# A change to a kernel

A Trainium2 kernel in raw Bass. Each change is traced through the code before it is run; then its result is given, and at the end why.

## The inputs

From the reference program:

~~~python
kernel_name = 'mk_xattn_ffn_d4_seqx_r4_4601e8'
~~~

The reference program's inputs, by name, type and shape:

~~~text
x: float32 [8, 512, 256]
ctx_1024: float32 [8, 512, 256]
mask_BxS2_if0: int32 [8, 512]
mask_Bx1x1xS2_bf1: bool [8, 1, 1, 512]
L0_xattn_Wk: float32 [256, 256]
L0_xattn_bk: float32 [256]
L0_xattn_Wv: float32 [256, 256]
L0_xattn_bv: float32 [256]
L0_xattn_Wq: float32 [256, 256]
L0_xattn_bq: float32 [256]
L0_xattn_Woff: float32 [80, 256]
L0_xattn_boff: float32 [80]
L0_xattn_Wo: float32 [256, 256]
L0_xattn_bo: float32 [256]
L0_ffn_router_w: float32 [256, 14]
L0_ffn_w1: float32 [14, 256, 512]
L0_ffn_b1: float32 [14, 512]
L0_ffn_w2: float32 [14, 512, 256]
L0_ffn_b2: float32 [14, 256]
L1_xattn_Wq: float32 [256, 256]
L1_xattn_bq: float32 [256]
L1_xattn_Wk: float32 [256, 256]
L1_xattn_bk: float32 [256]
L1_xattn_Wv: float32 [256, 256]
L1_xattn_bv: float32 [256]
L1_xattn_Wo: float32 [256, 256]
L1_xattn_bo: float32 [256]
L1_ffn_w1: float32 [1024, 256]
L1_ffn_b1: float32 [1024]
L1_ffn_w2: float32 [256, 1024]
L1_ffn_b2: float32 [256]
L2_xattn_W_Q: float32 [256, 1024]
L2_xattn_W_K: float32 [256, 1024]
L2_xattn_W_V: float32 [256, 1024]
L2_xattn_W_O: float32 [1024, 256]
L2_ffn_W_r: float32 [256, 256]
L2_ffn_W_k: float32 [256, 256]
L2_ffn_W_v: float32 [256, 256]
L2_ffn_mu_r: float32 [256]
L2_ffn_mu_k: float32 [256]
L3_xattn_Wq: float32 [256, 256]
L3_xattn_bq: float32 [256]
L3_xattn_Wk: float32 [256, 256]
L3_xattn_bk: float32 [256]
L3_xattn_Wv: float32 [256, 256]
L3_xattn_bv: float32 [256]
L3_xattn_Wo: float32 [256, 256]
L3_xattn_bo: float32 [256]
L3_ffn_g1: float32 [256]
L3_ffn_w_qkv: float32 [256, 768]
L3_ffn_w_o: float32 [256, 256]
L3_ffn_g2: float32 [256]
L3_ffn_w_router: float32 [256, 8]
L3_ffn_w1: float32 [8, 256, 512]
L3_ffn_w2: float32 [8, 512, 256]
~~~

## The kernel

This version passes the check below. Parts that the changes do not touch are left out, as marked.

~~~python
from contextlib import ExitStack
import concourse.bass as bass
from concourse import mybir
F32 = mybir.dt.float32
BF16 = mybir.dt.bfloat16
I32 = mybir.dt.int32
U32 = mybir.dt.uint32
ACT = mybir.ActivationFunctionType
ALU = mybir.AluOpType
AX_X = mybir.AxisListType.X
P = 128
B, S, D = 8, 512, 256
QT = S // P
TILES = B * QT
DK = D // P
H = 16
SLOT = 32
LN_EPS = 1e-5
RMS_EPS = 1e-6
NEG = -1e30
# ... lines 21 to 26 left out
        self.nc, self.ctx, self.dram = nc, ctx, dram
        self.n = 0
        def sb(name, shape, dt=F32):
            return ctx.enter_context(nc.sbuf_tensor(name, shape, dt))
        self.x = sb("x_res", [P, TILES, D])
        self.nT = sb("normed_T", [P, DK, B * S])
        self.ctxT = sb("ctx_T", [P, DK, B * S])
        self.ident = sb("ident", [P, P])
        self.ones = sb("ones", [P, P])
        self.eps = sb("eps", [P, 2])
        self.stage_sems = []
    def sem(self, name):
        self.n += 1
        self.stage_sems.append(self.nc.alloc_semaphore(name=f"{name}_{self.n}"))
        return self.stage_sems[-1]
    def end_stage(self):
        self.nc.clear_and_free_semaphores(self.stage_sems)
        self.nc.all_engine_barrier()
        self.stage_sems = []
def batch_cols(b):
    return bass.ds(b * S, S)
# ... lines 48 to 51 left out
        def _(sp):
            sp.dma_start(C.x[:], C.dram["x"].rearrange("b (t p) d -> p (b t) d", p=P)).then_inc(loaded, 16)
            sp.dma_start(C.ctxT[:], C.dram["ctx_T"].rearrange("(k p) t -> p k t", p=P)).then_inc(loaded, 16)
            sp.wait_ge(loaded, 32)
        @block.gpsimd
        def _(pool):
            nc.gpsimd.memset(C.ones[:], 1.0).then_inc(memset_done, 1)
            nc.gpsimd.memset(C.eps[:, 0:1], LN_EPS).then_inc(made, 1)
            nc.gpsimd.memset(C.eps[:, 1:2], RMS_EPS).then_inc(made, 1)
            pool.wait_ge(memset_done, 1)
            nc.gpsimd.affine_select(out=C.ident[:], in_=C.ones[:], compare_op=ALU.is_equal, fill=0.0, base=0,
                                    pattern=[[-1, P]], channel_multiplier=1).then_inc(made, 1)
    C.end_stage()
def norm_stage(nc, C, keep=None, gain=None, layer=True, src=None):
    src = C.x if src is None else src
    uid = C.n
    with ExitStack() as ctx:
        def sb(name, shape, dt=F32):
            return ctx.enter_context(nc.sbuf_tensor(f"{name}_{uid}", shape, dt))
# ... lines 71 to 77 left out
        turned = [ctx.enter_context(nc.psum_tensor(f"turned{i}_{uid}", [P, S], F32)) for i in range(2 * DK)]
# ... lines 79 to 84 left out
                def _(sp):
                    sp.dma_start(gain_row[:], gain.partition_broadcast(P)).then_inc(gain_loaded, 16)
# ... lines 87 to 136 left out
            def _(pe):
                with pe.Fori(0, B // 2) as pair:
                    for u in range(2):
                        b = pair * 2 + u
                        pe.wait_ge(normed_ready, b + 1)
                        pe.wait_ge(copied, pair * 2)
                        for k in range(DK):
                            for t in range(QT):
                                ins = nc.tensor.transpose(turned[2 * u + k][:, t * P:(t + 1) * P],
                                                          normed[:, u, t, k * P:(k + 1) * P], C.ident[:])
                        ins.then_inc(turned_ready, 1)
# ... lines 148 to 166 left out
        def _(sp):
            sp.dma_start(C.dram["out"].rearrange("b (t p) d -> p (b t) d", p=P), C.x[:]).then_inc(stored, 16)
            sp.wait_ge(stored, 16)
def attention_stage(nc, C, w, hd, cross=True, causal=False, rope=False, biased=False, masked=False, res=None):
    res = C.x if res is None else res
    uid = C.n
# ... lines 173 to 175 left out
    U = HG * QT
    VC = HG * hd
    KO = H * hd // P
    scale = float(hd) ** -0.5
    kvT = C.ctxT if cross else C.nT
    with ExitStack() as ctx:
        def sb(name, shape, dt=F32):
            return ctx.enter_context(nc.sbuf_tensor(f"{name}_{uid}", shape, dt))
        def psum(name, n):
            return [ctx.enter_context(nc.psum_tensor(f"{name}{i}_{uid}", [P, 512], F32)) for i in range(n)]
# ... lines 186 to 189 left out
        wo = sb("w_o", [P, KO, D])
# ... lines 191 to 193 left out
        kv_chunk = sb("kv_chunk", [P, DK, S])
        probs = [sb(f"probs{i}", [P, S]) for i in range(3)]
        probsT = [sb(f"probsT{i}", [P, S]) for i in range(2)]
        neg_max = sb("neg_max", [P, 4])
        sums = [sb(f"sums{u}", [P, U]) for u in range(2)]
        recip = sb("recip", [P, U])
        heads = sb("heads_out", [P, QT, H * hd])
        headsT = sb("heads_out_T", [P, KO, S])
        added = sb("added", [P, D])
        if rope:
            cos, sin = sb("cos", [P, S]), sb("sin", [P, S])
            turn_a, turn_b = sb("turn_a", [P, S]), sb("turn_b", [P, S])
        if biased:
            bq, bk = sb("b_q", [P, G]), sb("b_k", [P, G])
            bv, bo = sb("b_v", [P, H * hd]), sb("b_o", [P, D])
        if masked:
            mask_in = sb("mask_in", [1, B * S], mybir.dt.uint8)
            mask = sb("mask_bias", [1, B * S])
            mask_slot = sb("mask_slot", [1, P])
        if causal:
            future = sb("future", [P, P])
        ps_proj, ps_s, ps_t, ps_o = psum("ps_proj", 2), psum("ps_scores", 2), psum("ps_turned", 2), psum("ps_out", 2)
        weights, prepared = C.sem("weights"), C.sem("prepared")
        kv_staged, w_staged, projected = C.sem("kv_staged"), C.sem("w_staged"), C.sem("projected")
        q_ready, v_ready = C.sem("q_ready"), C.sem("v_ready")
        scored, maxed, exp_done = C.sem("scored"), C.sem("maxed"), C.sem("exp_done")
        turned, copied, summed = C.sem("turned"), C.sem("copied"), C.sem("summed")
        normalised, headsT_turned, headsT_copied = C.sem("normalised"), C.sem("headsT_turned"), C.sem("headsT_copied")
        out_ready, out_taken = C.sem("out_ready"), C.sem("out_taken")
        loads = [(w_all[m], w[m].rearrange("(c p) n -> p c n", p=P)) for m in names]
# ... lines 224 to 233 left out
        def keys(t):
            return (t + 1) * P if causal else S
# ... lines 236 to 239 left out
            def _(sp):
                for to, of in loads:
                    sp.dma_start(to[:], of).then_inc(weights, 16)
            @block.gpsimd
            def _(pool):
                pool.wait_ge(weights, 16 * len(loads))
                with pool.Fori(0, B) as b:
                    pool.wait_ge(projected, b * G)
                    nc.gpsimd.tensor_copy(kv_chunk[:], kvT[:, :, batch_cols(b)]).then_inc(kv_staged, 1)
                    with pool.Fori(0, G // 2) as pair:
                        for u in range(2):
                            g = pair * 2 + u
                            pool.wait_ge(projected, b * G + pair * 2)
                            for m in names:
                                nc.gpsimd.tensor_copy(w_g[m][u][:], w_all[m][:, :, bass.ds(g * P, P)]) \
                                    .then_inc(w_staged, 1)
# ... lines 256 to 427 left out
def stage_tensors(nc, ctx, uid):
    def sb(name, shape, dt=F32):
        return ctx.enter_context(nc.sbuf_tensor(f"{name}_{uid}", shape, dt))
    def psum(name, n, dt=F32):
        return [ctx.enter_context(nc.psum_tensor(f"{name}{i}_{uid}", [P, 2048 // mybir.dt.size(dt)], dt)) for i in range(n)]
    return sb, psum
def channel_mix_stage(nc, C, w):
    with ExitStack() as ctx:
        sb, psum = stage_tensors(nc, ctx, C.n)
        wr, wk, wv = (sb(n, [P, DK, D]) for n in ("w_r", "w_k", "w_v"))
        mu, rest = sb("mu", [P, 2, DK]), sb("one_less_mu", [P, 2, DK])
# ... lines 439 to 442 left out
        ps_k, ps_o = psum("ps_k", 2 * DK), psum("ps_rv", QT)
        weights, mixed_ready, k_ready = C.sem("weights"), C.sem("mixed_ready"), C.sem("k_ready")
        k_acted, out_ready, gate_ready, out_taken = C.sem("k_acted"), C.sem("out_ready"), C.sem("gate_ready"), C.sem("out_taken")
        with nc.Block() as block:
            @block.sync
            def _(sp):
                for to, of in ((wr, w["r"]), (wk, w["k"]), (wv, w["v"])):
                    sp.dma_start(to[:], of.rearrange("(c p) n -> p c n", p=P)).then_inc(weights, 16)
                sp.dma_start(mu[:], w["mu"]).then_inc(weights, 16)
# ... lines 452 to 509 left out
            def _(act):
                with act.Fori(0, B // 2) as pair:
                    for u in range(2):
                        b = pair * 2 + u
                        for t in range(QT):
                            act.wait_ge(out_ready, b * QT + t + 1)
                            if t >= 2:
                                act.wait_ge(out_taken, b * QT + t - 1)
                            else:
                                act.wait_ge(out_taken, b * QT)
                            nc.scalar.activation(gate[:, t % 2, :], ps_o[t][:, :D], ACT.Sigmoid).then_inc(gate_ready, 1)
    C.end_stage()
def router_stage(nc, C, w, experts, share, capacity=None, add=None):
    E, N = experts, TILES * experts
    BITS = 30
    with ExitStack() as ctx:
        sb, psum = stage_tensors(nc, ctx, C.n)
# ... lines 527 to 539 left out
            before, zeros = sb("before", [P, E, TILES]), sb("zeros", [P, TILES])
            lower = sb("lower", [P, P])
        ps_l, ps_t, ps_c, ps_e = psum("ps_logits", 2), psum("ps_turned", 2), psum("ps_counts", 1), psum("ps_equal", 2)
        weights, logitsT_ready, logitsT_copied = C.sem("weights"), C.sem("logitsT_ready"), C.sem("logitsT_copied")
        turned, taken, less_max, exp_ready = C.sem("turned"), C.sem("taken"), C.sem("less_max"), C.sem("exp_ready")
        counts_ready, counted, zeroed = C.sem("counts_ready"), C.sem("counted"), C.sem("zeroed")
        loads = [(wr, w["router"].rearrange("(c p) e -> p c e", p=P)), (first, w["first"].partition_broadcast(P))]
# ... lines 547 to 554 left out
            def _(sp):
                for to, of in loads:
                    sp.dma_start(to[:], of).then_inc(weights, 16)
            @block.gpsimd
            def _(pool):
                nc.gpsimd.memset(logitsT[:], 0.0).then_inc(zeroed, 1)
            @block.scalar
            def _(act):
                act.wait_ge(zeroed, 1)
                with act.Fori(0, B // 2) as pair:
                    for u in range(2):
                        b = pair * 2 + u
                        act.wait_ge(logitsT_ready, b + 1)
                        nc.scalar.activation(logitsT[:E, u, :], ps_l[u][:E, :], ACT.Copy).then_inc(logitsT_copied, 1)
                act.wait_ge(less_max, 1)
                nc.scalar.activation(probs[:], probs[:], ACT.Exp).then_inc(exp_ready, 1)
# ... lines 571 to 686 left out
def experts_stage(nc, C, w1, w2, experts, share, func, b1=None, b2=None):
    E, FK = experts, FFN // P
    with ExitStack() as ctx:
        sb, psum = stage_tensors(nc, ctx, C.n)
# ... lines 691 to 695 left out
            biased = sb("biased", [P, 2, D])
        ps_h, ps_y = psum("ps_hidden", FK), psum("ps_out", QT)
        loaded = [C.sem(f"expert_loaded{u}") for u in range(2)]
        hid_ready, hid_acted, out_ready, out_taken = C.sem("hid_ready"), C.sem("hid_acted"), C.sem("out_ready"), C.sem("out_taken")
# ... lines 700 to 702 left out
            def _(sp):
                with sp.Fori(0, E // 2) as pair:
                    for u in range(2):
                        e = pair * 2 + u
                        sp.wait_ge(out_taken, pair * (2 * B * QT))
                        sp.dma_start(w1_e[u][:], w1[e].rearrange("(c p) f -> p c f", p=P)).then_inc(loaded[u], 16)
                        sp.dma_start(w2_e[u][:], w2[e].rearrange("(c p) n -> p c n", p=P)).then_inc(loaded[u], 16)
                        if b1 is not None:
                            sp.dma_start(b1_e[u][:], b1[e]).then_inc(loaded[u], 16)
                            sp.dma_start(b2_e[u][:], b2[e].partition_broadcast(P)).then_inc(loaded[u], 16)
# ... lines 713 to 770 left out
def quantised_stage(nc, C, w):
    F = 1024
    FK = F // P
    with ExitStack() as ctx:
        sb, psum = stage_tensors(nc, ctx, C.n)
# ... lines 776 to 791 left out
        ident16 = sb("ident16", [P, P], BF16)
# ... lines 793 to 799 left out
        ps_h, ps_o = psum("ps_hidden", 4), psum("ps_out", 2)
# ... lines 801 to 805 left out
        hq_ready, out_ready, out_taken = C.sem("hq_ready"), C.sem("out_ready"), C.sem("out_taken")
# ... lines 807 to 811 left out
        def bias(dve, b, scale, inv, tmp):
# ... lines 813 to 820 left out
        with nc.Block() as block:
            @block.sync
            def _(sp):
                sp.dma_start(w1[:], w["w1"].rearrange("(c p) d -> p c d", p=P)).then_inc(loaded, 16)
                sp.dma_start(w2[:], w["w2"].rearrange("(c p) f -> p c f", p=P)).then_inc(loaded, 16)
                sp.dma_start(b1[:], w["b1"]).then_inc(loaded, 16)
                sp.dma_start(b2[:], w["b2"]).then_inc(loaded, 16)
            @block.gpsimd
            def _(pool):
                for i in range(2):
                    pool.wait_ge(top_ready, i + 1)
                    nc.gpsimd.partition_all_reduce(top_all[:, i:i + 1], top[:], P, bass.bass_isa.ReduceOp.max) \
                        .then_inc(top_reduced, 1)
            @block.vector
            def _(dve):
# ... lines 836 to 894 left out
                with dve.Fori(0, B // 2) as pair:
                    for u in range(2):
# ... lines 897 to 902 left out
                        for t in range(QT):
# ... lines 904 to 908 left out
                            x_tile = C.x[:, b * QT + t, :]
# ... lines 910 to 912 left out
            def _(act):
# ... lines 914 to 922 left out
                for c in range(DK):
                    with act.Fori(0, B // 2) as pair:
                        for u in range(2):
                            b = pair * 2 + u
                            act.wait_ge(n_ready, pair * 2 + c * B)
                            nc.scalar.activation(relu_n[:, u, :], C.nT[:, c, batch_cols(b)], ACT.Relu,
                                                 scale=r_in[:, 0:1]).then_inc(relu_ready, 1)
                act.wait_ge(scales_ready, 1)
                with act.Fori(0, B) as b:
                    for f in range(FK):
# ... lines 933 to 937 left out
                        nc.scalar.activation(relu_h[:, f % 2, :], ps_h[f % 4][:], ACT.Relu, scale=q_scale[:, f:f + 1],
                                             bias=q_bias[:, f:f + 1]).then_inc(relu2_ready, 1)
# ... lines 940 to 993 left out
def deformable_stage(nc, C, w):
    HD, ROWS = D // H, S + 1
    N = H * NK
    HALF = H // 2
    NH = HALF * NK
    PAIR = 4 * HD
    with ExitStack() as ctx:
        sb, psum = stage_tensors(nc, ctx, C.n)
        table = [nc.dram_tensor(f"kv_table{u}", [H * ROWS, PAIR], F32, kind="Internal").ap() for u in range(2)]
        wkv, wq, wo = sb("w_kv", [P, DK, 2 * D]), sb("w_q", [P, DK, D]), sb("w_o", [P, DK, D])
        woff = sb("w_off", [P, DK, N])
        bkv, bq, bo = sb("b_kv", [P, 2 * D]), sb("b_q", [P, D]), sb("b_o", [P, D])
        bq_col, boff = sb("b_q_col", [P, DK]), sb("b_off", [P, N])
        shift, row = sb("shift", [P, N]), sb("row", [P, N])
        mask_in, unmasked = sb("mask_in", [P, B, QT], I32), sb("unmasked", [P, B, QT])
        places = sb("places", [P, QT])
        length, inv_length, neg_length = sb("length", [P, B]), sb("inv_length", [P, B]), sb("neg_length", [P, B])
        n_chunk, kv_chunk = sb("n_chunk", [P, DK, S]), sb("kv_chunk", [P, DK, S])
# ... lines 1012 to 1023 left out
        zeros = sb("zeros", [H, PAIR])
        heads, headsT = sb("heads_out", [P, QT, D]), sb("heads_out_T", [P, DK, S])
        added = sb("added", [P, D])
        ps_kv, ps_q, ps_qT = psum("ps_kv", 2), psum("ps_q", 2), psum("ps_qT", 2)
        ps_off, ps_o = psum("ps_off", 1), psum("ps_out", 1)
# ... lines 1029 to 1040 left out
        out_ready, out_taken = C.sem("out_ready"), C.sem("out_taken")
        loads = [(wkv, w["wkv"].rearrange("(c p) n -> p c n", p=P)), (wq, w["wq"].rearrange("(c p) n -> p c n", p=P)),
# ... lines 1043 to 1049 left out
        with nc.Block() as block:
            @block.sync
            def _(sp):
# ... lines 1053 to 1059 left out
                with sp.Fori(0, B // 2) as pair:
                    for u in range(2):
                        b = pair * 2 + u
                        sp.wait_ge(kv_taken, (b + 1) * QT)
                        for t in range(QT):
                            for ahead in range(2):
                                sp.dma_start(table_of(u, ahead)[t * P:(t + 1) * P],
                                             kv[u][:, t, :].rearrange("p (h c) -> p h c", h=H)).then_inc(table_written[u], 16)
                sp.wait_ge(table_written[0], B // 2 * 32 * QT)
                sp.wait_ge(table_written[1], B // 2 * 32 * QT)
            @block.gpsimd
            def _(pool):
                nc.gpsimd.memset(zeros[:], 0.0).then_inc(zeroed, 1)
                nc.gpsimd.iota(places[:], [[P, QT]], base=0, channel_multiplier=1,
                               allow_small_or_imprecise_dtypes=True).then_inc(places_ready, 1)
                with pool.Fori(0, B // 2) as pair:
                    for u in range(2):
                        with pool.Fori(0, QT // 2) as tpair:
                            for v in range(2):
# ... lines 1079 to 1081 left out
                                for half in range(2):
                                    pool.wait_ge(got_used[half], tile)
                                    pool.wait_ge(borders, 64)
                                    pool.sem_inc(gathers_begun, 1)
# ... lines 1086 to 1092 left out
            def _(act):
                act.wait_ge(loaded, 16 * len(loads))
                with act.Fori(0, B) as b:
# ... lines 1096 to 1104 left out
                    for half in range(2 * QT):
                        act.wait_ge(shifted, b * (2 * QT) + half + 1)
                        nc.scalar.activation(score[:], score[:], ACT.Exp).then_inc(exp_ready, 1)
            @block.tensor
            def _(pe):
                pe.wait_ge(loaded, 16 * len(loads))
                pe.wait_ge(parts_ready, 1)
                nc.tensor.matmul(ps_off[0][:, :B], C.ones[:], length[:], start=True, stop=True).then_inc(length_ready, 1)
                pe.wait_ge(parts_ready, 2)
                with pe.Fori(0, B) as b:
# ... lines 1115 to 1148 left out
                    for t in range(QT):
# ... lines 1150 to 1154 left out
                        ins.then_inc(out_ready, 1)
            @block.vector
            def _(dve):
                dve.wait_ge(loaded, 16 * len(loads))
# ... lines 1159 to 1169 left out
                with dve.Fori(0, B // 2) as pair:
                    for u in range(2):
                        b = pair * 2 + u
                        now = bass.ds(b, 1)
                        dve.wait_ge(table_written[u], pair * (32 * QT))
                        for t in range(QT):
# ... lines 1176 to 1178 left out
                            nc.vector.tensor_tensor(q[u][:, t, :], ps_q[t % 2][:, :D], bq[:], ALU.add).then_inc(q_taken, 1)
# ... lines 1180 to 1217 left out
                        for t in range(QT):
                            tile = b * QT + t
                            for half in range(2):
                                own = slice(half * NH, (half + 1) * NH)
                                dve.wait_ge(gathered[half], (tile + 1) * (16 * NH))
                                pairs = got[half][:]
                                by = lambda m: m[u][:, t, own].unsqueeze(2).broadcast_to([P, NH, 2 * HD])
# ... lines 1225 to 1258 left out
                        dve.sem_inc(sampled, 1)
                        for c in range(DK):
                            dve.wait_ge(headsT_turned, b * DK + c + 1)
                            nc.vector.tensor_copy(headsT[:, c, :], ps_qT[c][:]).then_inc(headsT_copied, 1)
                        for t in range(QT):
                            dve.wait_ge(out_ready, b * QT + t + 1)
                            nc.vector.tensor_tensor(added[:], ps_o[0][:, :D], bo[:], ALU.add).then_inc(out_taken, 1)
                            dve.drain()
                            x_tile = C.x[:, b * QT + t, :]
# ... lines 1268 to 1273 stand in the diff
        share = ctx.enter_context(nc.sbuf_tensor("share", [P, TILES, E0], F32))
        share0, share3 = share, share[:, :, :E3]
        y = C.ctxT[:].rearrange("p c (t d) -> p (c t) d", d=D)
        def cross(l, hd, **more):
            norm_stage(nc, C)
            w = {n: d[f"{l}_w{n}"] for n in "qkvo"}
# ... lines 1280 to 1287 stand in the diff
            experts_stage(nc, C, d["L0_w1"], d["L0_w2"], E0, share0, ACT.Gelu, d["L0_b1"], d["L0_b2"])
        def ffn1():
            norm_stage(nc, C)
            quantised_stage(nc, C, dict(w1=d["L1_w1"], w2=d["L1_w2"], b1=d["L1_b1"], b2=d["L1_b2"]))
        def ffn2():
            norm_stage(nc, C)
# ... lines 1294 to 1301 stand in the diff
            experts_stage(nc, C, d["L3_w1"], d["L3_w2"], E3, share3, ACT.Relu)
        load_stage(nc, C)
        steps = {
            "L0x": lambda: (norm_stage(nc, C), deformable_stage(nc, C, {n: d[f"L0_{n}"] for n in (
                "wkv", "bkv", "wq", "bq", "bq_col", "woff", "boff", "shift", "wo", "bo", "mask", "row")})),
# ... lines 1307 to 1309 left out
            "L2x": lambda: cross("L2", 64),
            "L2f": ffn2,
            "L3x": lambda: cross("L3", 16, biased=True, masked=True),
            "L3f": ffn3,
        }
# ... lines 1315 to 1343 stand in the diff
    o["L0_bq_col"] = a["L0_xattn_bq"].reshape(DK, P).T
    o["L0_woff"], o["L0_boff"] = a["L0_xattn_Woff"].T, a["L0_xattn_boff"]
    o["L0_wo"], o["L0_bo"] = a["L0_xattn_Wo"].T, a["L0_xattn_bo"]
    o["L0_mask"] = a["mask_BxS2_if0"].reshape(B, QT, P).transpose(2, 0, 1)
    o["L0_shift"] = np.tile(np.arange(-NK // 2, NK + -NK // 2, dtype=np.float32), H)
# ... lines 1349 to 1352 left out
    o["L1_w1"], o["L1_w2"] = a["L1_ffn_w1"], a["L1_ffn_w2"]
    o["L1_b1"], o["L1_b2"] = a["L1_ffn_b1"].reshape(-1, P).T, a["L1_ffn_b2"].reshape(-1, P).T
    o["L2_wr"], o["L2_wk2"], o["L2_wv2"] = (a[f"L2_ffn_W_{n}"].T for n in "rkv")
    o["L2_mu"] = np.stack([a[f"L2_ffn_mu_{n}"].reshape(DK, P).T for n in "rk"], axis=1)
# ... lines 1357 to 1374 stand in the diff
def kernel(**inputs):
    import numpy as np
    import concourse.bacc as bacc
    from concourse.bass_utils import run_bass_kernel_spmd
# ... lines 1379 to 1384 left out
~~~

## The check

Each version is built for the chip and then run in the instruction-level simulator with its race detector on. The run must end, and the outputs must be finite and agree with the reference within bounds. A version can fail by a data race, a semaphore race, a deadlock, NaN or inf, wrong values, a read of memory that it has not written, or a refusal by the build. The simulator fills memory that was never written with NaN and refuses most reads of bytes that still belong to an earlier tile.

## Change 1, to the kernel above

~~~diff
--- before.py
+++ after.py
@@ -1268,6 +1268,393 @@
                             nc.vector.tensor_tensor(x_tile, x_tile, added[:], ALU.add)
                             dve.drain()
     C.end_stage()
+def stacked_attention_stage(nc, C, w, cross=True, causal=False, rope=False, biased=False, masked=False, res=None):
+    res = C.x if res is None else res
+    uid = C.n
+    HD = D // H
+    HH, HQ = H // DK, H // DK // 2
+    U = HQ * QT
+    Q_PARTS, K_PARTS = (0, 0, 1, 1, 0, 2), (0, 1, 0, 1, 2, 0)
+    MAX_ROW = 6 * HD + int(masked)
+    ROWS = MAX_ROW + 3
+    VW = HD + 1
+    scale = float(HD) ** -0.5
+    kvT = C.ctxT if cross else C.nT
+    USES0, USES1 = (3, 2) if rope else (2, 1)
+    STACKS = 12 * HQ + int(masked)
+    with ExitStack() as ctx:
+        sb, psum = stage_tensors(nc, ctx, uid)
+        names = ["q", "k", "v"] + (["q_swap", "k_swap"] if rope else [])
+        W = {m: sb(f"w_{m}", [P, DK, D]) for m in names}
+        wo = sb("w_o", [P, DK, D])
+        kv_chunk = sb("kv_chunk", [P, DK, S])
+        full = {m: sb(f"{m}_full", [P, S]) for m in "qk"}
+        rest = sb("rest", [P, S])
+        parts = {m: [sb(f"{m}_parts{c}", [P, 3, S], BF16) for c in range(DK)] for m in "qk"}
+        stack = {m: [sb(f"{m}_stack{c}", [P, HH, S], BF16) for c in range(DK)] for m in "qk"}
+        v = [sb(f"v{c}", [P, QT, HH, VW]) for c in range(DK)]
+        neg_max = [sb(f"neg_max{x}", [P, P]) for x in range(2)]
+        max_rest = sb("max_rest", [U, P])
+        max_parts = [sb(f"max_parts{x}", [U, 3, P], BF16) for x in range(2)]
+        exps = [sb(f"exps{i}", [P, QT, S]) for i in range(2)]
+        recip = sb("recip", [P, HQ, QT])
+        heads, headsT = sb("heads_out", [P, QT, D]), sb("heads_out_T", [P, DK, S])
+        added = sb("added", [P, D])
+        if rope:
+            cos, sin = sb("cos", [P, S]), sb("sin", [P, S])
+            turn_a, turn_b = sb("turn_a", [P, S]), sb("turn_b", [P, S])
+        if biased:
+            bq, bk = sb("b_q", [P, DK]), sb("b_k", [P, DK])
+            bv, bo = sb("b_v", [P, D]), sb("b_o", [P, D])
+        if masked:
+            mask_in = sb("mask_in", [1, B * S], mybir.dt.uint8)
+            mask = sb("mask_bias", [1, B * S], BF16)
+        if causal:
+            future = sb("future", [P, 2, P])
+            future16, ident16 = sb("future16", [P, 2, P], BF16), sb("ident16", [P, P], BF16)
+        ps_p, ps_s, ps_t = psum("ps_proj", 2), psum("ps_scores", 2), psum("ps_scores_T", 2)
+        ps_m, ps_o = psum("ps_max", 1)[0], psum("ps_out", 1)[0]
+        weights, prepared, cleared = C.sem("weights"), C.sem("prepared"), C.sem("cleared")
+        kv_staged = C.sem("kv_staged")
+        q_projected, k_projected, v_projected = C.sem("q_projected"), C.sem("k_projected"), C.sem("v_projected")
+        taken0, taken1, v_ready = C.sem("bank0_taken"), C.sem("bank1_taken"), C.sem("v_ready")
+        full_ready, q_split, k_split = C.sem("full_ready"), C.sem("q_split"), C.sem("k_split")
+        stacked = [C.sem(f"stacked{x}") for x in range(2)]
+        scored, maxed, max_turned, max_split = C.sem("scored"), C.sem("maxed"), C.sem("max_turned"), C.sem("max_split")
+        max_stacked = [C.sem(f"max_stacked{x}") for x in range(2)]
+        scored_T, exp_done, roped = C.sem("scored_T"), C.sem("exp_done"), C.sem("roped")
+        summed, normalised = C.sem("summed"), C.sem("normalised")
+        turned, headsT_ready, out_ready = C.sem("turned"), C.sem("headsT_ready"), C.sem("out_ready")
+        loads = [(W[m], w[m].rearrange("(c p) n -> p c n", p=P)) for m in names]
+        loads += [(wo, w["o"].rearrange("(c p) n -> p c n", p=P))]
+        if rope:
+            loads += [(cos, w["cos"]), (sin, w["sin"])]
+        if biased:
+            loads += [(bq, w["bq"]), (bk, w["bk"]),
+                      (bv, w["bv"].partition_broadcast(P)), (bo, w["bo"].partition_broadcast(P))]
+        if masked:
+            loads += [(mask_in, w["mask"])]
+        if causal:
+            loads += [(future, w["future"])]
+        def keys(t):
+            return (t + 1) * P if causal else S
+        def first_query(t):
+            return t * P if causal else 0
+        def steps(eng, project, values, quad, output):
+            for c in range(DK):
+                project(0, c, USES0 * c, USES1 * c)
+                values(0, c, USES0 * c)
+            quad(None, (0, 0))
+            quad(None, (0, 1))
+            def batch(b, last):
+                more = 0 if last else 1
+                per0, per1 = DK * USES0 + 3, DK * USES1 + 3
+                at0, at1 = DK * USES0 + b * per0, DK * USES1 + b * per1
+                for c in range(DK):
+                    if more:
+                        project(b + 1, c, at0 + c * USES0, at1 + c * USES1)
+                    for x in range(2):
+                        g = 2 * c + x
+                        ahead = (b, g + 2) if g < 2 else ((b + 1, g - 2) if more else None)
+                        quad((b, g), ahead)
+                    if more:
+                        values(b + 1, c, at0 + c * USES0)
+                output(b, at0 + more * DK * USES0, at1 + more * DK * USES1)
+            with eng.Fori(0, B - 1) as b:
+                batch(b, False)
+            batch(B - 1, True)
+        with nc.Block() as block:
+            @block.sync
+            def _(sp):
+                for to, of in loads:
+                    sp.dma_start(to[:], of).then_inc(weights, 16)
+                sp.wait_ge(cleared, 8)
+                if masked:
+                    sp.wait_ge(prepared, 1)
+                def stack_quad(b, g):
+                    c, x = g // 2, g % 2
+                    own = slice(x * HQ, (x + 1) * HQ)
+                    sp.wait_ge(k_split, b * DK + c + 1)
+                    sp.wait_ge(q_split, b * DK + c + 1)
+                    for m, order in (("q", Q_PARTS), ("k", K_PARTS)):
+                        for i, part in enumerate(order):
+                            for h in range(x * HQ, (x + 1) * HQ):
+                                sp.dma_start(stack[m][c][i * HD:(i + 1) * HD, h, :],
+                                             parts[m][c][h * HD:(h + 1) * HD, part, :]).then_inc(stacked[x], 16)
+                    if masked:
+                        sp.dma_start(stack["k"][c][6 * HD:6 * HD + 1, own, :],
+                                     mask[:, batch_cols(b)].unsqueeze(1).broadcast_to([1, HQ, S])).then_inc(stacked[x], 16)
+                def quad(now, ahead):
+                    if now is None:
+                        stack_quad(*ahead)
+                    elif not (isinstance(now[0], int) and now[0] == B - 1):
+                        b, g = now
+                        sp.wait_ge(scored_T, (b * 4 + g + 1) * U)
+                        stack_quad(b + 1, g)
+                    if ahead is not None:
+                        b, g = ahead
+                        c, x = g // 2, g % 2
+                        sp.wait_ge(max_split, b * 4 + g + 1)
+                        for i in range(3):
+                            sp.dma_start(stack["q"][c][MAX_ROW + i:MAX_ROW + i + 1, x * HQ:(x + 1) * HQ, :]
+                                         .rearrange("o h (t s) -> o (h t) s", s=P),
+                                         max_parts[x][:, i, :].unsqueeze(0)).then_inc(max_stacked[x], 16)
+                none = lambda *a: None
+                steps(sp, none, none, quad, none)
+            @block.gpsimd
+            def _(pool):
+                for c in range(DK):
+                    for m in "qk":
+                        nc.gpsimd.memset(stack[m][c][6 * HD:6 * HD + 4], 1.0).then_inc(cleared, 1)
+                    nc.gpsimd.memset(v[c][:, :, :, HD:], 1.0).then_inc(cleared, 1)
+                    nc.gpsimd.memset(neg_max[c][:], 0.0).then_inc(cleared, 1)
+                pool.wait_ge(weights, 16 * len(loads))
+                def project(b, c, at0, at1):
+                    if c == 0:
+                        pool.wait_ge(v_projected, b * DK)
+                        nc.gpsimd.tensor_copy(kv_chunk[:], kvT[:, :, batch_cols(b)]).then_inc(kv_staged, 1)
+                    n = b * DK + c
+                    for m, split in (("q", q_split), ("k", k_split)):
+                        pool.wait_ge(full_ready, 2 * n + (1 if m == "q" else 2))
+                        nc.gpsimd.tensor_tensor(rest[:], full[m][:], parts[m][c][:, 0, :], ALU.subtract)
+                        pool.drain()
+                        nc.gpsimd.tensor_copy(parts[m][c][:, 1, :], rest[:])
+                        pool.drain()
+                        nc.gpsimd.tensor_tensor(parts[m][c][:, 2, :], rest[:], parts[m][c][:, 1, :], ALU.subtract)
+                        pool.drain().then_inc(split, 1)
+                none = lambda *a: None
+                steps(pool, project, none, none, none)
+            @block.tensor
+            def _(pe):
+                pe.wait_ge(weights, 16 * len(loads))
+                pe.wait_ge(prepared, 1)
+                pe.wait_ge(cleared, 8)
+                pe.sem_inc(summed, 1)
+                def matmuls(bank, m, c, rhs, done):
+                    for i in range(DK):
+                        ins = nc.tensor.matmul(bank[:], W[m][:, i, c * P:(c + 1) * P], rhs(i), start=(i == 0),
+                                               stop=(i == DK - 1))
+                    if done is not None:
+                        ins.then_inc(done, 1)
+                def project(b, c, at0, at1):
+                    of_n = lambda i: C.nT[:, i, batch_cols(b)]
+                    of_kv = lambda i: kvT[:, i, batch_cols(b)]
+                    pe.wait_ge(taken0, at0)
+                    if rope:
+                        pe.wait_ge(taken1, at1)
+                        matmuls(ps_p[0], "q", c, of_n, None)
+                        matmuls(ps_p[1], "q_swap", c, of_n, q_projected)
+                        pe.wait_ge(taken0, at0 + 1)
+                        pe.wait_ge(taken1, at1 + 1)
+                        matmuls(ps_p[0], "k", c, of_kv, None)
+                        matmuls(ps_p[1], "k_swap", c, of_kv, k_projected)
+                    else:
+                        matmuls(ps_p[0], "q", c, of_n, q_projected)
+                        pe.wait_ge(taken1, at1)
+                        matmuls(ps_p[1], "k", c, of_kv, k_projected)
+                def values(b, c, at0):
+                    pe.wait_ge(taken0, at0 + USES0 - 1)
+                    pe.wait_ge(kv_staged, b + 1)
+                    for t in range(QT):
+                        for i in range(DK):
+                            ins = nc.tensor.matmul(ps_p[0][:, t * P:(t + 1) * P], kv_chunk[:, i, t * P:(t + 1) * P],
+                                                   W["v"][:, i, c * P:(c + 1) * P], start=(i == 0), stop=(i == DK - 1))
+                    ins.then_inc(v_projected, 1)
+                def scores(b, g, h):
+                    c, x, hh = g // 2, g % 2, (g % 2) * HQ + h
+                    for t in range(QT):
+                        unit = (b * 4 + g) * U + h * QT + t
+                        pe.wait_ge(maxed, unit)
+                        if h == 0 and t == 0:
+                            pe.wait_ge(stacked[x], (b * DK + c + 1) * (16 * STACKS))
+                        ins = nc.tensor.matmul(ps_s[t % 2][:, :keys(t)], stack["q"][c][:MAX_ROW, hh, t * P:(t + 1) * P],
+                                               stack["k"][c][:MAX_ROW, hh, :keys(t)], start=True, stop=not causal)
+                        if causal:
+                            ins = nc.tensor.matmul(ps_s[t % 2][:, t * P:keys(t)], ident16[:], future16[:, 0, :],
+                                                   start=False, stop=True)
+                        ins.then_inc(scored, 1)
+                def scores_T(b, g, h):
+                    c, x, hh = g // 2, g % 2, (g % 2) * HQ + h
+                    for t in range(QT):
+                        unit = (b * 4 + g) * U + h * QT + t
+                        pe.wait_ge(exp_done, unit)
+                        if h == 0 and t == 0:
+                            pe.wait_ge(max_stacked[x], (b * DK + c + 1) * 48)
+                        q0 = first_query(t)
+                        ins = nc.tensor.matmul(ps_t[t % 2][:, q0:], stack["k"][c][:ROWS, hh, t * P:(t + 1) * P],
+                                               stack["q"][c][:ROWS, hh, q0:], start=True, stop=not causal)
+                        if causal:
+                            ins = nc.tensor.matmul(ps_t[t % 2][:, q0:q0 + P], ident16[:], future16[:, 1, :],
+                                                   start=False, stop=True)
+                        ins.then_inc(scored_T, 1)
+                def sums(b, g, h):
+                    c, hh = g // 2, (g % 2) * HQ + h
+                    m = b * 4 + g
+                    if h == 0:
+                        pe.wait_ge(normalised, m)
+                        pe.wait_ge(v_ready, b * DK + c + 1)
+                    pe.wait_ge(exp_done, m * U + (h + 1) * QT + 1)
+                    for t in range(QT):
+                        n = keys(t) // P
+                        for i in range(n):
+                            at = (h * QT + t) * VW
+                            ins = nc.tensor.matmul(ps_o[:, at:at + VW], exps[h % 2][:, i, t * P:(t + 1) * P],
+                                                   v[c][:, i, hh, :], start=(i == 0), stop=(i == n - 1))
+                    ins.then_inc(summed, 1)
+                def quad(now, ahead):
+                    for h in range(HQ):
+                        if now is not None:
+                            scores_T(*now, h)
+                        if ahead is not None:
+                            scores(*ahead, h)
+                        if now is not None and h:
+                            sums(*now, h - 1)
+                    if ahead is not None:
+                        m = ahead[0] * 4 + ahead[1]
+                        pe.wait_ge(maxed, (m + 1) * U + 1)
+                        pe.wait_ge(max_split, m)
+                        nc.tensor.transpose(ps_m[:, :P], neg_max[ahead[1] % 2][:], C.ident[:]).then_inc(max_turned, 1)
+                    if now is not None:
+                        sums(*now, HQ - 1)
+                def output(b, at0, at1):
+                    taken = (taken0, taken1)
+                    for c in range(DK):
+                        pe.wait_ge(taken[c], (at0, at1)[c])
+                        pe.wait_ge(normalised, (b + 1) * 4)
+                        for t in range(QT):
+                            ins = nc.tensor.transpose(ps_p[c][:, t * P:(t + 1) * P], heads[:, t, c * P:(c + 1) * P],
+                                                      C.ident[:])
+                        ins.then_inc(turned, 1)
+                    for t in range(QT):
+                        pe.wait_ge(headsT_ready, b + 1)
+                        pe.wait_ge(taken[t % 2], (at0, at1)[t % 2] + 1 + t // 2)
+                        for c in range(DK):
+                            ins = nc.tensor.matmul(ps_p[t % 2][:, :D], headsT[:, c, t * P:(t + 1) * P], wo[:, c, :],
+                                                   start=(c == 0), stop=(c == DK - 1))
+                        ins.then_inc(out_ready, 1)
+                none = lambda *a: None
+                steps(pe, project, values, quad, output)
+            @block.scalar
+            def _(act):
+                act.wait_ge(prepared, 1)
+                act.sem_inc(exp_done, 1)
+                def scored_before(b, c):
+                    return 0 if isinstance(b, int) and b == 0 else (b - 1) * (4 * U) + (2 * c + 2) * U
+                def project(b, c, at0, at1):
+                    n = b * DK + c
+                    for i, (m, ready, by, bank, taken) in enumerate((("q", q_projected, scale, 0, taken0),
+                                                                     ("k", k_projected, 1.0, 1, taken1))):
+                        split = q_split if m == "q" else k_split
+                        act.wait_ge(split, n)
+                        act.wait_ge(scored, scored_before(b, c))
+                        if rope:
+                            act.wait_ge(roped, 2 * n + i + 1)
+                            nc.scalar.activation(parts[m][c][:, 0, :], full[m][:], ACT.Copy).then_inc(full_ready, 1)
+                        else:
+                            act.wait_ge(ready, n + 1)
+                            args = dict(scale=by, bias=(bq if m == "q" else bk)[:, c:c + 1] if biased else 0.0)
+                            nc.scalar.activation(full[m][:], ps_p[bank][:], ACT.Identity, **args)
+                            nc.scalar.activation(parts[m][c][:, 0, :], ps_p[bank][:], ACT.Identity, **args).then_inc(taken, 1)
+                            act.drain().then_inc(full_ready, 1)
+                def quad(now, ahead):
+                    if now is None:
+                        return
+                    b, g = now
+                    m = b * 4 + g
+                    for h in range(HQ):
+                        for t in range(QT):
+                            unit = m * U + h * QT + t
+                            act.wait_ge(scored_T, unit + 1)
+                            if t == 0:
+                                act.wait_ge(summed, m * HQ + h)
+                            q0 = first_query(t)
+                            nc.scalar.activation(exps[h % 2][:, t, q0:], ps_t[t % 2][:, q0:], ACT.Exp).then_inc(exp_done, 1)
+                def output(b, at0, at1):
+                    for c in range(DK):
+                        act.wait_ge(turned, b * DK + c + 1)
+                        nc.scalar.activation(headsT[:, c, :], ps_p[c][:], ACT.Copy).then_inc((taken0, taken1)[c], 1)
+                    act.drain().then_inc(headsT_ready, 1)
+                none = lambda *a: None
+                steps(act, project, none, quad, output)
+            @block.vector
+            def _(dve):
+                dve.wait_ge(weights, 16 * len(loads))
+                if masked:
+                    nc.vector.tensor_scalar(mask[:], mask_in[:], 1.0, -NEG, ALU.subtract, ALU.mult)
+                if biased:
+                    nc.vector.tensor_scalar(bq[:], bq[:], scale, None, ALU.mult)
+                if causal:
+                    nc.vector.tensor_copy(future16[:], future[:])
+                    nc.vector.tensor_copy(ident16[:], C.ident[:])
+                dve.drain().then_inc(prepared, 2)
+                dve.wait_ge(cleared, 8)
+                dve.sem_inc(maxed, 1)
+                def project(b, c, at0, at1):
+                    if rope:
+                        n = b * DK + c
+                        for i, (m, ready, by) in enumerate((("q", q_projected, scale), ("k", k_projected, 1.0))):
+                            dve.wait_ge(ready, n + 1)
+                            dve.wait_ge(q_split if m == "q" else k_split, n)
+                            nc.vector.scalar_tensor_tensor(out=turn_a[:], in0=ps_p[0][:], scalar=by, in1=cos[:],
+                                                           op0=ALU.mult, op1=ALU.mult).then_inc(taken0, 1)
+                            nc.vector.scalar_tensor_tensor(out=turn_b[:], in0=ps_p[1][:], scalar=by, in1=sin[:],
+                                                           op0=ALU.mult, op1=ALU.mult).then_inc(taken1, 1)
+                            dve.drain()
+                            nc.vector.tensor_tensor(full[m][:], turn_a[:], turn_b[:], ALU.add).then_inc(roped, 1)
+                            dve.drain()
+                def values(b, c, at0):
+                    dve.wait_ge(v_projected, b * DK + c + 1)
+                    of = ps_p[0][:].rearrange("p (t h d) -> p t h d", t=QT, h=HH)
+                    if biased:
+                        by = bv[:, c * P:(c + 1) * P].rearrange("p (h d) -> p h d", h=HH).unsqueeze(1) \
+                            .broadcast_to([P, QT, HH, HD])
+                        nc.vector.tensor_tensor(v[c][:, :, :, :HD], of, by, ALU.add).then_inc(v_ready, 1)
+                    else:
+                        nc.vector.tensor_copy(v[c][:, :, :, :HD], of).then_inc(v_ready, 1)
+                    dve.drain().then_inc(taken0, 1)
+                def quad(now, ahead):
+                    if ahead is not None:
+                        b, g = ahead
+                        m, x = b * 4 + g, g % 2
+                        for h in range(HQ):
+                            for t in range(QT):
+                                dve.wait_ge(scored, m * U + h * QT + t + 1)
+                                nc.vector.tensor_reduce(neg_max[x][:, h * QT + t:h * QT + t + 1],
+                                                        ps_s[t % 2][:, :keys(t)], AX_X, ALU.max, negate=True).then_inc(maxed, 1)
+                        dve.wait_ge(max_turned, m + 1)
+                        dve.wait_ge(max_stacked[x], (b * DK + g // 2) * 48)
+                        nc.vector.tensor_copy(max_parts[x][:, 0, :], ps_m[:U, :P])
+                        dve.drain()
+                        nc.vector.tensor_tensor(max_rest[:], ps_m[:U, :P], max_parts[x][:, 0, :], ALU.subtract)
+                        dve.drain()
+                        nc.vector.tensor_copy(max_parts[x][:, 1, :], max_rest[:])
+                        dve.drain()
+                        nc.vector.tensor_tensor(max_parts[x][:, 2, :], max_rest[:], max_parts[x][:, 1, :], ALU.subtract)
+                        dve.drain().then_inc(max_split, 1)
+                    if now is not None:
+                        b, g = now
+                        dve.wait_ge(summed, (b * 4 + g + 1) * HQ + 1)
+                        of = ps_o[:, :U * VW].rearrange("p (h t w) -> p h t w", h=HQ, t=QT)
+                        nc.vector.reciprocal(recip[:], of[:, :, :, HD])
+                        dve.drain()
+                        to = heads[:, :, g * HQ * HD:(g + 1) * HQ * HD].rearrange("p t (h d) -> p t h d", h=HQ)
+                        nc.vector.tensor_tensor(to, of.rearrange("p h t w -> p t h w")[:, :, :, :HD],
+                                                recip[:].rearrange("p h t -> p t h").unsqueeze(3).broadcast_to([P, QT, HQ, HD]),
+                                                ALU.mult).then_inc(normalised, 1)
+                def output(b, at0, at1):
+                    for t in range(QT):
+                        dve.wait_ge(out_ready, b * QT + t + 1)
+                        x_tile = res[:, b * QT + t, :]
+                        taken = (taken0, taken1)[t % 2]
+                        if biased:
+                            nc.vector.tensor_tensor(added[:], ps_p[t % 2][:, :D], bo[:], ALU.add).then_inc(taken, 1)
+                            dve.drain()
+                            nc.vector.tensor_tensor(x_tile, x_tile, added[:], ALU.add)
+                            dve.drain()
+                        else:
+                            nc.vector.tensor_tensor(x_tile, x_tile, ps_p[t % 2][:, :D], ALU.add).then_inc(taken, 1)
+                steps(dve, project, values, quad, output)
+    C.end_stage()
 def build(nc, d, stages=None):
     with ExitStack() as ctx:
         C = Core(nc, ctx, d)
@@ -1280,8 +1667,11 @@
             if more.get("biased"):
                 w.update({n: d[f"{l}_{n}"] for n in ("bq", "bk", "bv", "bo")})
             if more.get("masked"):
-                w.update(mask=d["mask"], mask_slot=d["mask_slot"])
-            attention_stage(nc, C, w, hd, **more)
+                w["mask"] = d["mask"]
+            if hd == 16:
+                stacked_attention_stage(nc, C, w, **more)
+            else:
+                attention_stage(nc, C, w, hd, **more)
         def ffn0():
             norm_stage(nc, C)
             router_stage(nc, C, dict(router=d["L0_router"], first=d["first0"]), E0, share0)
@@ -1294,8 +1684,8 @@
             channel_mix_stage(nc, C, dict(r=d["L2_wr"], k=d["L2_wk2"], v=d["L2_wv2"], mu=d["L2_mu"]))
         def ffn3():
             norm_stage(nc, C, keep=y, gain=d["L3_g1"])
-            attention_stage(nc, C, {n: d[f"L3f_{n}"] for n in ("q", "k", "q_swap", "k_swap", "v", "o", "cos", "sin", "future")},
-                            16, cross=False, causal=True, rope=True, res=y)
+            stacked_attention_stage(nc, C, {n: d[f"L3f_{n}"] for n in ("q", "k", "q_swap", "k_swap", "v", "o", "cos", "sin", "future")},
+                                    cross=False, causal=True, rope=True, res=y)
             norm_stage(nc, C, gain=d["L3_g2"], layer=False, src=y)
             router_stage(nc, C, dict(router=d["L3_router"], first=d["first3"], lower=d["lower"]), E3, share3,
                          capacity=CAP, add=y)
@@ -1315,29 +1705,19 @@
         for name in stages or steps:
             steps[name]()
         store_stage(nc, C)
-def slots(w):
-    import numpy as np
-    out = np.zeros((w.shape[0], H, SLOT), w.dtype)
-    out[:, :, :16] = w.reshape(w.shape[0], H, 16)
-    return out.reshape(w.shape[0], H * SLOT)
-def slot_bias(b):
-    return slots(b[None])[0].reshape(4, P).T
 def lay_out(a):
     import numpy as np
     o = {"x": a["x"], "ctx_T": a["ctx_1024"].reshape(B * S, D).T}
     for l in ("L1", "L3"):
-        o[f"{l}_wq"] = slots(a[f"{l}_xattn_Wq"].T)
-        o[f"{l}_wk"] = slots(a[f"{l}_xattn_Wk"].T)
+        o[f"{l}_wq"] = a[f"{l}_xattn_Wq"].T
+        o[f"{l}_wk"] = a[f"{l}_xattn_Wk"].T
         o[f"{l}_wv"] = a[f"{l}_xattn_Wv"].T
         o[f"{l}_wo"] = a[f"{l}_xattn_Wo"].T
-        o[f"{l}_bq"] = slot_bias(a[f"{l}_xattn_bq"])
-        bk = slots(a[f"{l}_xattn_bk"][None])[0].reshape(4, P).T
-        o[f"{l}_bk"] = bk
+        o[f"{l}_bq"], o[f"{l}_bk"] = (a[f"{l}_xattn_b{n}"].reshape(DK, P).T for n in "qk")
         o[f"{l}_bv"], o[f"{l}_bo"] = a[f"{l}_xattn_bv"], a[f"{l}_xattn_bo"]
     for n in "qkvo":
         o[f"L2_w{n}"] = a[f"L2_xattn_W_{n.upper()}"]
     o["mask"] = a["mask_Bx1x1xS2_bf1"].reshape(1, B * S).view(np.uint8)
-    o["mask_slot"] = np.tile(np.eye(1, SLOT, 16, dtype=np.float32), (1, 4))
     o["L0_wkv"] = np.concatenate([a[f"L0_xattn_W{n}"].T.reshape(D, H, 16) for n in "kv"], axis=2).reshape(D, 2 * D)
     o["L0_bkv"] = np.concatenate([a[f"L0_xattn_b{n}"].reshape(H, 16) for n in "kv"], axis=1).reshape(2 * D)
     o["L0_wq"], o["L0_bq"] = a["L0_xattn_Wq"].T, a["L0_xattn_bq"]
@@ -1357,18 +1737,18 @@
     o["L3_g1"], o["L3_g2"] = a["L3_ffn_g1"], a["L3_ffn_g2"]
     q, k, v = np.split(a["L3_ffn_w_qkv"], 3, axis=1)
     swap = np.arange(D) ^ 1
-    o["L3f_q"], o["L3f_k"], o["L3f_q_swap"], o["L3f_k_swap"] = slots(q), slots(k), slots(q[:, swap]), slots(k[:, swap])
+    o["L3f_q"], o["L3f_k"], o["L3f_q_swap"], o["L3f_k_swap"] = q, k, q[:, swap], k[:, swap]
     o["L3f_v"], o["L3f_o"] = v, a["L3_ffn_w_o"]
     o["L3_w1"], o["L3_w2"] = a["L3_ffn_w1"], a["L3_ffn_w2"]
     theta = np.float32(10000.0) ** (np.float32(-2.0) * (np.arange(8, dtype=np.float32) / np.float32(16)))
     angle = (np.arange(S, dtype=np.float32)[:, None] * theta[None, :]).astype(np.float32)
-    feature = np.arange(P) % SLOT
-    inside = (feature < 16)[:, None]
-    pair = np.minimum(feature, 15) // 2
+    feature = np.arange(P) % 16
+    pair = feature // 2
     sign = np.where(feature % 2 == 0, -1.0, 1.0)[:, None]
-    o["L3f_cos"] = (np.cos(angle).T[pair] * inside).astype(np.float32)
-    o["L3f_sin"] = (np.sin(angle).T[pair] * sign * inside).astype(np.float32)
-    o["L3f_future"] = (np.triu(np.ones((P, P)), 1) * NEG).astype(np.float32)
+    o["L3f_cos"] = (np.cos(angle).T[pair]).astype(np.float32)
+    o["L3f_sin"] = (np.sin(angle).T[pair] * sign).astype(np.float32)
+    later = np.triu(np.ones((P, P)), 1)
+    o["L3f_future"] = (np.stack([later, later.T], axis=1) * NEG).astype(np.float32)
     o["lower"] = np.triu(np.ones((P, P), np.float32), 1)
     o["first0"], o["first3"] = np.arange(E0, 0, -1, dtype=np.float32), np.arange(E3, 0, -1, dtype=np.float32)
     return {k: np.ascontiguousarray(v) for k, v in o.items()}
~~~

### Trace

1. The diff, hunk by hunk.
 - New `stacked_attention_stage`: bf16 `parts` and `stack`, `max_parts`, `exps`, eight PSUM banks, and semaphores `stacked[x]`, `max_stacked[x]`, `scored`, `scored_T`, `max_split`, `taken0/1` and others.
 - `cross`: hd 16 now uses the new stage, and `mask_slot` goes.
 - `ffn3`: the causal rope attention uses the new stage.
 - `lay_out`: slot padding goes, biases become [P, DK], cos/sin lose the `inside` mask, and `L3f_future` becomes [P, 2, P].

2. Constants. D=256, H=16, DK=2 give HD=16, HH=8, HQ=4, U=16. L1 or L3 cross: USES=(2,1), STACKS=48, or 49 masked. ROWS is 99, or 100 masked, within 128 partitions.

3. Does PSUM fit? ps_proj 2 + ps_scores 2 + ps_scores_T 2 + ps_max 1 + ps_out 1 = 8 banks. In ps_out, U*VW = 16*17 = 272 fp32, inside 512. It fits.

4. Does SBUF fit? Rope and causal stage, bytes per partition:
 - W 10240, wo 2048, kv_chunk 4096, full 4096, rest 2048, parts 12288, stack 32768, v 4352, neg_max 1024, max_rest 512, max_parts 1536, exps 16384, recip 64, heads 4096, headsT 4096, added 1024.
 - Rope tensors 8192 and causal tensors 1792.
 - The sum is 110656.
 The masked and biased form is 100672 - 4096 + 16 + 2048 + 12288 = 110928. Core holds 99336, so the larger total is 210264 plus `share` at 128*E0. The Trainium skill's SBUF page puts the usable size at about 208 KiB, leaving about 2,500 for `share`. E0 is set on a line left out, so no refusal can be claimed.

5. Are the constant rows written before use? `memset(stack[m][c][6 * HD:6 * HD + 4], 1.0)` fills partitions 96 to 99. `cleared` gets four increments per c, 8 in all, matching every `wait_ge(cleared, 8)`. `neg_max` is fully zeroed, so the 128-column transpose reads written bytes.

6. Is `parts` overwritten too early? ACT waits `scored_before(b, c)` = (b-1)*64 + (2c+2)*16. For b=1, c=0 this is 32, so quads (0,0) and (0,1) have been scored. PE scores only after the `stacked` DMAs, so those DMAs have finished reading `parts`. For c=1 it is 64. Pool waits on `full_ready`, which comes after that, and its count 2n+1 or 2n+2 matches ACT's q-then-k order. Closed by that wait.

7. Prologue of `steps` for PE and SP. PE runs `project` and `values` for c=0 and 1, then `quad(None, (0, 0))` and `quad(None, (0, 1))`. SP has only `quad`. With `now is None` it does `stack_quad(*ahead)`:
 - (0,0) sends 48 DMAs on `stacked[0]`, giving 768;
 - (0,1) sends 48 on `stacked[1]`, giving 768.
 PE's `scores(0,0,0)` waits `stacked[0]` >= (0+0+1)*768 = 768, which is met. `maxed` begins at 1 by `sem_inc` and reaches 17 after 16 reductions, so the transpose's `(m + 1) * U + 1` = 17 is met. `max_split` reaches 1 and SP writes three max rows, `max_stacked[0]` = 48. The second quad runs likewise. The prologue completes.

8. Which call stacks quads (0,2) and (0,3)? The other SP branch, for `now = (b, g)`, is `sp.wait_ge(scored_T, (b * 4 + g + 1) * U)` then `stack_quad(b + 1, g)`. It stacks only batch b+1, so batches 1 to 7 are covered for g = 0..3. The prologue covers (0,0) and (0,1) only. The `ahead` part writes only the max rows. No printed call stacks (0,2) or (0,3).

9. Follow batch 0's first quad, `quad((0, 0), (0, 2))`.
 - PE, h=0: `scores_T(0, 0, 0)` issues four units. It needs `max_stacked[0]` >= 48, which is there, and `exp_done` >= 0, 1, 2, 3, supplied by the initial 1 and ACT's Exps. `scored_T` becomes 4.
 - PE next: `scores(0, 2, 0)`, with c=1, x=0 and t=0, waits `stacked[0]` >= (0*2+1+1)*768 = 1536. The semaphore stands at 768.
 - SP: `wait_ge(scored_T, (0 + 0 + 1) * U)` = 16, before `stack_quad(1, 0)`.
 `scored_T` is 4. Units 4 to 15 come from `scores_T` at h=1, 2, 3, which sit behind the blocked wait on PE's own stream.

10. Could anything else raise either count? `stacked[0]` is incremented only inside `stack_quad` by SP, whose next call follows the `scored_T` wait. `scored_T` is incremented only by PE's `scores_T`. ACT's four Exps cannot raise either. PE needs 1536 from SP and SP needs 16 from PE: a cycle on every schedule.
 The masked and rope forms multiply by 784 or 768, with the same ratio of one quad stacked against two required.

11. Could the missing stack be read first, giving a read of unwritten bytes? `stack["q"][1]`, rows 0 to 95, is indeed unwritten in batch 0, but the matmul that would read it stands behind the unmet wait. The totals agree with an omission: over the kernel `stacked[0]` gets 1 + 7*2 = 15 quads, while the last wait asks for 16.

12. Remaining places. `max_parts[x][:, i, :].unsqueeze(0)` puts 16 partitions behind a unit leading dimension. The Trainium skill's DMA page warns that DGE takes partitions from dim 0 only, but it does not say what a size-1 leading dim does, so this stays a risk without a settled result. In `lay_out`, feature = arange(P) % 16 matches packed 16-wide heads, and the two stacked triangles match [query, key] and its transpose.

13. Weighing. Space depends on the unseen E0 and the DMA view is open. The wait cycle in the first batch is certain from printed lines, whichever form runs first. The forecast is that the run stops there, with PE on `stacked[0]` and SP on `scored_T`.

Verdict before the run: it deadlocks (chance of passing: 4 in 100).

### Result

The version was refused by the build.

~~~text
ValueError: I-3789: neuron-cc cannot compile the DMA traced at kernel.py:1399. Its source access pattern on max_parts0_68 is [[1, 1], [384, 16], [1, 128]] ([step, count] in elements, after Bass reshaped it to match the other side), starting at element 0. Dim 0 has a step of 1, but dim 0 on SB visits partitions, which are 384 elements apart in this tensor. To stay inside one partition, make that partition dim 0 with a count of 1 and put the steps in later dims, for example tile[p : p + 1, :].rearrange("o (a b) -> o a b", b=...). To visit several partitions, step a multiple of 384 elements, or issue one DMA for each step of dim 0.
  line 1764, in kernel: return run_bass_kernel_spmd(nc, [arrays], core_ids=[0]).results[0]["out"]
~~~

## Trying a fix

The message names the source of the max-row DMA, `max_parts[x][:, i, :].unsqueeze(0)`. On `max_parts0_68`, shape [U, 3, P], one partition is 3 * 128 = 384 elements. The added leading dimension is [1, 1], and the 16 partitions fall to dim 1 as [384, 16], where dim 0 must select partitions. Step 12 left this open. The destination is one partition with 16 pieces, so one repair is one DMA per source partition; two-sided reshaping could recreate the pattern. Each quad then adds 3 * 16 * 16 = 768 to `max_stacked[x]`, so both waits must change from 48. Steps 8 to 10 also hold: (0, 2) and (0, 3) are never stacked. They can be stacked after PE has waited for the earlier quad of the same `stacked[x]`, so here SP issues them after `max_split`.

~~~diff
--- before.py
+++ after.py
@@ -1397,7 +1397,10 @@
                         sp.wait_ge(max_split, b * 4 + g + 1)
                         for i in range(3):
-                            sp.dma_start(stack["q"][c][MAX_ROW + i:MAX_ROW + i + 1, x * HQ:(x + 1) * HQ, :]
-                                         .rearrange("o h (t s) -> o (h t) s", s=P),
-                                         max_parts[x][:, i, :].unsqueeze(0)).then_inc(max_stacked[x], 16)
+                            for n in range(U):
+                                h, t = x * HQ + n // QT, n % QT
+                                sp.dma_start(stack["q"][c][MAX_ROW + i:MAX_ROW + i + 1, h, t * P:(t + 1) * P],
+                                             max_parts[x][n:n + 1, i, :]).then_inc(max_stacked[x], 16)
+                        if now is None:
+                            stack_quad(b, g + 2)
                 none = lambda *a: None
                 steps(sp, none, none, quad, none)
@@ -1480,5 +1483,5 @@
                         pe.wait_ge(exp_done, unit)
                         if h == 0 and t == 0:
-                            pe.wait_ge(max_stacked[x], (b * DK + c + 1) * 48)
+                            pe.wait_ge(max_stacked[x], (b * DK + c + 1) * (48 * U))
                         q0 = first_query(t)
                         ins = nc.tensor.matmul(ps_t[t % 2][:, q0:], stack["k"][c][:ROWS, hh, t * P:(t + 1) * P],
@@ -1623,5 +1626,5 @@
                                                         ps_s[t % 2][:, :keys(t)], AX_X, ALU.max, negate=True).then_inc(maxed, 1)
                         dve.wait_ge(max_turned, m + 1)
-                        dve.wait_ge(max_stacked[x], (b * DK + g // 2) * 48)
+                        dve.wait_ge(max_stacked[x], (b * DK + g // 2) * (48 * U))
                         nc.vector.tensor_copy(max_parts[x][:, 0, :], ps_m[:U, :P])
                         dve.drain()
~~~

Each max-row DMA now has one partition in dim 0 and 128 contiguous elements on both sides, so the refused pattern is gone. `max_stacked[x]` ends at 16 * 768 = 12288, as its last wait asks. `stacked[x]` now receives all 16 quads, and `max_split` orders the extra prologue stacks after PE's first wait. The new risks are the larger DMA count and faults in the causal or masked forms that the build refusal hid; those forms have not run. Chance of passing: 73 in 100.

The patched version failed with a data race.

~~~text
RaceCondition: Serialization hazard (Pool instruction with Q7 core 0 writing SBUF partitions 96-111 then Pool instruction with Q7 core 6 writing SBUF partitions 96-111): the earlier instruction is Pool instruction #2575 and engine Pool is only synchronized with Pool instructions through #2573 when the current instruction issues; two Q7 cores both reading, or both writing, the same 16 SBUF partitions at the same time can corrupt data and hang the Pool engine (seen on trn2 hardware). Make the Pool engine wait for the earlier instruction's completion before it issues the current one.
Earlier instruction:
I-4576 :  PL Memset out=[dt.bfloat16@k_stack0_68_set+393216:[[4096, 4], [1, 4096]]] mode=Const constant=16256  update:S[cleared_71]++1
Current instruction:
I-4577 :  PL Memset out=[dt.float32@v0_68_set+16:[[544, 128], [17, 32]]] mode=Const constant=1065353216  update:S[cleared_71]++1
~~~

### A second try, on top of the first

The first fault is gone: the refused DMA is absent, and the build went on to another fault that it hid. The message concerns the setup memsets that change 1 adds to Pool. I-4576 clears `stack["k"][0][6 * HD:6 * HD + 4]`, at partition 96; counted from that start, core 0 writes there. I-4577 clears `v[0]` from partition 0, where partitions 96-111 belong to core 6. Pool is synchronised only through #2573 while the earlier memset is #2575. The same slip recurs when `neg_max[0]` on all partitions precedes the `stack["q"][1]` memset at 96. A repair here can wait at each change of start partition. `cleared` gets two counts from the stacks and two more from `v` and `neg_max`, so the waits are `4 * c + 2` and `4 * c + 4`.

~~~diff
--- before.py
+++ after.py
@@ -1410,6 +1410,8 @@
                     for m in "qk":
                         nc.gpsimd.memset(stack[m][c][6 * HD:6 * HD + 4], 1.0).then_inc(cleared, 1)
+                    pool.wait_ge(cleared, 4 * c + 2)
                     nc.gpsimd.memset(v[c][:, :, :, HD:], 1.0).then_inc(cleared, 1)
                     nc.gpsimd.memset(neg_max[c][:], 0.0).then_inc(cleared, 1)
+                    pool.wait_ge(cleared, 4 * c + 4)
                 pool.wait_ge(weights, 16 * len(loads))
                 def project(b, c, at0, at1):
~~~

The waits ask for 2, 4, 6 and 8, each exactly what the memsets issued so far supply, so none can block, and `cleared` still ends at 8. Every change between start partitions 96 and 0 now follows completion. The later Pool work in `project` starts at partition 0. The remaining risk lies in semaphore ordering or values inside the attention loop, especially the causal and masked forms, which the run has not reached. Chance of passing: 77 in 100.

The patched version passed the check.

The run confirms the patched version in the simulator, not on a chip. It cures both messages and the missing stacks; no run tested the last alone. Against "the build went on", the second fault was a race in the run. Each quad now issues 48 max-row DMAs instead of 3, and the wait for 8 adds unneeded order.

## Why change 1 failed

The rule that decides the refusal is in the message: dim 0 on SB visits partitions. The Trainium skill's DMA page gives the reason, that DGE takes the partition from dim 0 only. It describes a later dimension that steps partitions as mis-addressing data; this build refuses the pattern instead. Before the change neither the stage nor this DMA existed.

The hidden race has its own rule, in the second message: two Q7 cores must not both read, or both write, the same 16 SBUF partitions at once. Cores are counted from the operand's start partition, and the Trainium skill's GPSIMD page says that consecutive Pool instructions are no barrier between cores. Incrementing `cleared` does not by itself order these memsets on Pool, and here Pool waits for nothing between them.

The missing stacks have a third: PE's wait counts quads (0, 2) and (0, 3), so SP must issue them before any wait that depends on PE's later work.

On a chip. The build refuses this version, so no program exists and nothing reaches a chip.

The trace in hindsight. Step 12 reached the right line and recalled the dim 0 rule, but stopped at "a risk without a settled result". The rule it recalled already covers a leading dimension of size 1: dim 0 then names one partition, and the later step of 384 elements may not visit others. Writing out the pattern from `[U, 3, P]` would have shown the breach. Step 7 had already assumed these DMAs were legal when it counted `max_stacked[0]` = 48, and step 13 ranked a run-time fault above a build-time one, although a refusal comes first whatever the schedule.

Step 5 checked that the memsets covered their bytes, but not which Q7 cores wrote them, so it passed over the race that the second run showed.

The wait cycle of steps 8 to 10 holds when recounted. No run showed it, because the build stopped first. The patched version does not have it: SP stacks quads (0, 2) and (0, 3) in the prologue, each after the `max_split` wait.

To carry over. When a change adds an SBUF-side DMA with `unsqueeze` or `rearrange`, write out its [step, count] list from the tile's shape and check that only dim 0 visits partitions, before tracing any semaphore. For Pool compute instructions with no wait for the earlier one's completion between them, adjacent or not, compare their start partitions and which core touches which 16 partitions.
